# A change to a kernel

A Trainium2 kernel in raw Bass. Each change is traced through the code before it is run; then its result is given, and at the end why.

## The inputs

From the reference program:

~~~python
kernel_name = 'mk_rec_standalone_d1_rec_r8_06926e'
_drawn_inputs = setup_inputs
def setup_inputs(seed: int=0):
    np.random.seed(seed)
    _w = jnp.asarray
    def _rec_inputs():
        import jax
        import jax.numpy as jnp
        _rk = jax.random.key(seed)
        r_inputs = -0.000292821 + 1.00034 * jax.random.normal(jax.random.fold_in(_rk, 1), (1024, 32, 64), jnp.float32)
        return r_inputs
    r_inputs = _rec_inputs()
    def _L0_rec_setup():
        import jax, jax.numpy as jnp
        import numpy as np
        B, F_SIZE, DIM = (256, 32, 64)
        LAYER_SIZES = (128, 128)
        def _cin_forward(inputs, Ws, bs):
            batch, _, dim = inputs.shape
            x0 = inputs
            h = inputs
            finals = []
            n_layers = len(Ws)
            for i in range(n_layers):
                H = h.shape[1]
                M = x0.shape[1]
                z = jnp.einsum('bhd,bmd->bhmd', h, x0).reshape(batch, H * M, dim)
                out = jnp.einsum('bcd,oc->bod', z, Ws[i]) + bs[i][None, :, None]
                out = jax.nn.relu(out)
                size = Ws[i].shape[0]
                if i != n_layers - 1:
                    h = out[:, :size // 2, :]
                    finals.append(out[:, size // 2:, :])
                else:
                    finals.append(out)
            result = jnp.concatenate(finals, axis=1)
            return jnp.sum(result, axis=-1)
        key = jax.random.key(seed)
        k1, k2, k3 = jax.random.split(key, 3)
        inputs = jax.random.normal(k1, (B, F_SIZE, DIM), dtype=jnp.float32)
        W0 = jax.random.normal(k2, (128, F_SIZE * F_SIZE), dtype=jnp.float32) * 0.03
        b0 = jnp.zeros((128,), dtype=jnp.float32)
        W1 = jax.random.normal(k3, (128, 64 * F_SIZE), dtype=jnp.float32) * 0.03
        b1 = jnp.zeros((128,), dtype=jnp.float32)
        return {'inputs': inputs, 'W0': W0, 'b0': b0, 'W1': W1, 'b1': b1}
    _L0_rec_all = _L0_rec_setup()
    _L0_rec_in = {k: v for k, v in _L0_rec_all.items() if k in ('W0', 'b0', 'W1', 'b1')}
    del _L0_rec_all
    return {'r_inputs': r_inputs, 'L0_rec_W0': _L0_rec_in['W0'], 'L0_rec_b0': _L0_rec_in['b0'], 'L0_rec_W1': _L0_rec_in['W1'], 'L0_rec_b1': _L0_rec_in['b1']}
def setup_inputs(seed=0):
    import zlib
    import numpy as np
    out = dict(_drawn_inputs(seed))
    spreads = {'L0_rec_b0': (0.0, 0.1), 'L0_rec_b1': (0.0, 0.1)}
    factors = {}
    for name, (base, spread) in spreads.items():
        noise = np.random.default_rng([zlib.crc32(name.encode()), seed]).standard_normal(out[name].shape)
        drawn = base * np.exp(spread * noise) if base else spread * noise
        out[name] = jnp.asarray(drawn.astype(out[name].dtype))
    for name, factor in factors.items():
        out[name] = (out[name] * factor).astype(out[name].dtype)
    return out
~~~

## The kernel

This version passes the check below.

~~~python
from contextlib import ExitStack
import concourse.bass as bass
from concourse import mybir
F32 = mybir.dt.float32
F32R = mybir.dt.float32r
ALU = mybir.AluOpType
ACT = mybir.ActivationFunctionType
AX_X = mybir.AxisListType.X
P = 128
N = 512
H = 64
DIM = 64
BPC = N // DIM
BODY = 4
RING = 4
GPC = 5
LOADS = 3
SLABS = (4, 4, 4, 4, 3)
BY_POOL = (3, 3, 3, 3, 1)
BY_DVE = (0, 0, 0, 0, 1)
SPLIT = tuple(p + d for p, d in zip(BY_POOL, BY_DVE))
assert SPLIT[0:4] == (3, 3, 3, 3)
PAIRS = 40
COPY1, COPY2, COPY3 = [(0, 0, 40)], [(40, 0, 24), (104, 24, 16)], [(64, 0, 40)]
def past(count, n):
    return not isinstance(count, int) or count >= n
def build(nc, fields, spread, w0, w0swap, w1, takes, b0, b1, outT):
    S = fields.shape[1]
    CHUNKS = S // N
    BATCH = S // DIM
    assert CHUNKS % BODY == 0 and (BODY * GPC) % RING == 0
    with ExitStack() as ctx:
        def sb(name, shape, dt=F32):
            return ctx.enter_context(nc.sbuf_tensor(name, shape, dt))
        def ps(name, shape):
            return ctx.enter_context(nc.psum_tensor(name, shape, F32))
        def sem(name):
            return ctx.enter_context(nc.semaphore(name))
        qv = sb("qv", [P, BODY, 5, N])
        au = sb("au", [P, 2, 2, N])
        z = sb("z", [P, RING, 4, N])
        zh = sb("zh", [P, RING, 4, N], F32R)
        zl = sb("zl", [P, RING, 4, N], F32R)
        pair_h = sb("pair_h", [P, 2, N], F32R)
        pair_l = sb("pair_l", [P, N], F32R)
        staged_w1 = z[:, RING - 2].rearrange("p s n -> p (s n)").rearrange("p (s o) -> p s o", o=P)
        staged = z[:, RING - 1].rearrange("p s n -> p (s n)").rearrange("p (s o) -> p s o", o=P)
        staged_w0, staged_w0swap = staged[:, 0:5], staged[:, 5:10]
        w0f = sb("w0f", [P, 5, P])
        w0h = sb("w0h", [P, 5, P], F32R)
        w0l = sb("w0l", [P, 5, P], F32R)
        wuv_low = sb("wuv_low", [P, P])
        wuv = sb("wuv", [P, P], F32R)
        w1f = sb("w1f", [P, 4, P])
        w1h = sb("w1h", [P, 16, P], F32R)
        w1l = sb("w1l", [P, 16, P], F32R)
        takes_sb = sb("takes_sb", [P, 2])
        b0_sb = sb("b0_sb", [P, 1])
        b1_sb = sb("b1_sb", [P, 1])
        h = sb("h", [H, 2, N])
        p_sb = sb("p_sb", [P, 4, N])
        r1 = sb("r1", [P, N])
        sum0 = sb("sum0", [P, BATCH])
        sum1 = sb("sum1", [P, BATCH])
        p_ps = ps("p_ps", [P, 4, N])
        au_ps = ps("au_ps", [P, 2, N])
        out0 = ps("out0", [P, N])
        out1 = ps("out1", [P, N])
        w0_loaded = sem("w0_loaded")
        w1_loaded = sem("w1_loaded")
        x_loaded = [sem(f"x_loaded{s}") for s in range(BODY)]
        w0f_ready = sem("w0f_ready")
        w0h_ready = sem("w0h_ready")
        w0l_ready = sem("w0l_ready")
        w1h_ready = sem("w1h_ready")
        w1l_ready = sem("w1l_ready")
        au_ready = sem("au_ready")
        z_ready = sem("z_ready")
        zh_ready = sem("zh_ready")
        zl_pool_ready = sem("zl_pool_ready")
        zl_dve_ready = sem("zl_dve_ready")
        pair_ready = sem("pair_ready")
        pair_h_ready = sem("pair_h_ready")
        pair_l_ready = sem("pair_l_ready")
        group_done = sem("group_done")
        layer0_done = sem("layer0_done")
        h_ready = sem("h_ready")
        p_spread = sem("p_spread")
        p_ready = sem("p_ready")
        r1_ready = sem("r1_ready")
        sum0_ready = sem("sum0_ready")
        sum1_ready = sem("sum1_ready")
        stored = sem("stored")
        block = ctx.enter_context(nc.Block())
        def is_last(c, n=1):
            return isinstance(c, int) and c >= CHUNKS - n
        def group1(c, j):
            return c * GPC + 2 + j - is_last(c)
        def slot1(c, k, j):
            return (k * GPC + 2 + j - is_last(c)) % RING
        def group0(c):
            return c if isinstance(c, int) and c < 2 else (c - 2) * GPC + 6
        def slot0(c, k):
            return c % RING if isinstance(c, int) and c < 2 else ((k - 2) % BODY * GPC + 6) % RING
        def among1(c, j, slabs):
            has = [n > 0 for n in slabs]
            return 2 * has[4] + c * sum(has) + sum(has[:j + 1]) - (has[4] and is_last(c))
        def among0(c, slabs):
            has = [n > 0 for n in slabs]
            return (c + 1) * has[4] if isinstance(c, int) and c < 2 else 2 * has[4] + (c - 1) * sum(has)
        def run(eng, chunk):
            for k in range(BODY):
                chunk(k, k)
            with eng.Fori(BODY, CHUNKS - BODY, BODY) as base:
                for k in range(BODY):
                    chunk(base + k, k)
            for k in range(BODY):
                chunk(CHUNKS - BODY + k, k)
        def next_(k, n=1):
            return (k + n) % BODY
        @block.sync
        def _(sp):
            def load(c, k):
                if past(c, 2):
                    sp.wait_ge(au_ready, c - 1)
                sp.dma_start(au[:, k % 2], spread[0:2, :, bass.ds(c * N, N)].rearrange("a p n -> p a n")).then_inc(x_loaded[k], 16)
                if past(c, BODY):
                    sp.wait_ge(z_ready, (c - BODY) * GPC + 6)
                sp.dma_start(qv[:, k, 0:4], bass.AP(fields.tensor, c * N, [[0, 16], [4 * S, 8], [S, 4], [1, N]])).then_inc(x_loaded[k], 16)
                sp.dma_start(qv[:, k, 4], spread[2, :, bass.ds(c * N, N)]).then_inc(x_loaded[k], 16)
            def spread_h(c, k):
                sp.wait_ge(h_ready, c + 1)
                for i in range(4):
                    sp.dma_start(p_sb[:, i], h[i:H:4, k % 2].unsqueeze(1).to_broadcast([H // 4, 8, N])).then_inc(p_spread, 16)
            def chunk(c, k):
                load(c, k)
                if past(c, 2):
                    spread_h(c - 2, k % 2)
            sp.dma_start(staged_w0, w0).then_inc(w0_loaded, 16)
            sp.dma_start(staged_w0swap, w0swap).then_inc(w0_loaded, 16)
            run(sp, chunk)
            spread_h(CHUNKS - 2, 0)
            spread_h(CHUNKS - 1, 1)
            sp.wait_ge(sum0_ready, CHUNKS)
            sp.wait_ge(sum1_ready, CHUNKS)
            sp.dma_start(outT[0:64, :], sum0[H:P, :]).then_inc(stored, 16)
            sp.dma_start(outT[64:192, :], sum1[:, :]).then_inc(stored, 16)
            sp.wait_ge(stored, 32)
        @block.scalar
        def _(act):
            act.dma_start(takes_sb[:], takes).then_inc(w0_loaded, 16)
            act.dma_start(b0_sb[:], b0).then_inc(w0_loaded, 16)
            def fetch(c, k):
                act.wait_ge(x_loaded[k], 16 * LOADS * (c // BODY + 1))
                if past(c, 1):
                    act.wait_ge(pair_l_ready, 2 * c)
                nc.scalar.activation(au_ps[:], au[:, k % 2], ACT.Copy).then_inc(au_ready, 1)
            def high(j, group, slot):
                if SPLIT[j]:
                    act.wait_ge(z_ready, group + 1)
                    nc.scalar.activation(zh[:, slot, 0:SPLIT[j]], z[:, slot, 0:SPLIT[j]], ACT.Copy).then_inc(zh_ready, 1)
            def high_pair(c):
                act.wait_ge(pair_ready, c + 1)
                if past(c, 1):
                    act.wait_ge(layer0_done, c)
                nc.scalar.activation(pair_h[:], au_ps[:], ACT.Copy).then_inc(pair_h_ready, 1)
            def relu_h(c, k):
                act.wait_ge(layer0_done, c + 1)
                nc.scalar.activation(h[:, k % 2], out0[0:H], ACT.Relu, bias=b0_sb[0:H]).then_inc(h_ready, 1)
            def fetch_p(c):
                act.wait_ge(p_spread, 4 * 16 * (c + 1))
                if past(c, 1):
                    act.wait_ge(z_ready, group1(c - 1, 3) + 1)
                nc.scalar.activation(p_ps[:], p_sb[:], ACT.Copy).then_inc(p_ready, 1)
            def sums0(c):
                for b in range(BPC):
                    row = out0[H:P, b * DIM:(b + 1) * DIM]
                    last = nc.scalar.activation(row, row, ACT.Relu, bias=b0_sb[H:P],
                                                accum_out=sum0[H:P, bass.ds(c * BPC + b, 1)])
                last.then_inc(sum0_ready, 1)
            def relu1(c):
                act.wait_ge(group_done, group1(c, 3) + 1)
                if past(c, 1):
                    act.wait_ge(sum1_ready, c)
                nc.scalar.activation(r1[:], out1[:], ACT.Relu, bias=b1_sb[:]).then_inc(r1_ready, 1)
            fetch(0, 0)
            act.wait_ge(w0f_ready, 1)
            nc.scalar.activation(w0h[:], w0f[:], ACT.Copy).then_inc(w0h_ready, 1)
            high(4, group0(0), slot0(0, 0))
            high_pair(0)
            act.wait_ge(w1_loaded, 3 * 16)
            nc.scalar.activation(w1h[:], staged_w1, ACT.Copy).then_inc(w1h_ready, 1)
            fetch(1, 1)
            high(4, group0(1), slot0(1, 1))
            relu_h(0, 0)
            sums0(0)
            high_pair(1)
            fetch_p(0)
            def chunk(c, k):
                high(0, group1(c, 0), slot1(c, k, 0))
                if past(c, 1):
                    relu1(c - 1)
                high(1, group1(c, 1), slot1(c, k, 1))
                if not is_last(c):
                    relu_h(c + 1, next_(k))
                high(2, group1(c, 2), slot1(c, k, 2))
                if not is_last(c, 2):
                    fetch(c + 2, next_(k, 2))
                if not is_last(c):
                    sums0(c + 1)
                    fetch_p(c + 1)
                high(3, group1(c, 3), slot1(c, k, 3))
                if not is_last(c, 2):
                    high(4, group0(c + 2), slot0(c + 2, next_(k, 2)))
                    high_pair(c + 2)
            run(act, chunk)
            relu1(CHUNKS - 1)
        @block.gpsimd
        def _(pool):
            for dst, src in ((staged_w1, w1), (b1_sb[:], b1), (w1f[:], w1.rearrange("p (j i) o -> p j i o", i=4)[:, :, 3])):
                pool.dma_start(dst, src).then_inc(w1_loaded, 16)
            def low(j, highs, slot):
                if BY_POOL[j]:
                    pool.wait_ge(zh_ready, highs)
                    nc.gpsimd.tensor_tensor(zl[:, slot, 0:BY_POOL[j]], z[:, slot, 0:BY_POOL[j]],
                                            zh[:, slot, 0:BY_POOL[j]].bitcast(F32), ALU.subtract).then_inc(zl_pool_ready, 1)
            low(4, among0(0, SPLIT), slot0(0, 0))
            low(4, among0(1, SPLIT), slot0(1, 1))
            def chunk(c, k):
                for j in range(4):
                    low(j, among1(c, j, SPLIT), slot1(c, k, j))
                if not is_last(c, 2):
                    low(4, among0(c + 2, SPLIT), slot0(c + 2, next_(k, 2)))
            run(pool, chunk)
        @block.vector
        def _(dve):
            def products0(c, k):
                slot = slot0(c, k)
                dve.wait_ge(x_loaded[k], 16 * LOADS * (c // BODY + 1))
                dve.wait_ge(au_ready, c + 1)
                if past(c, 2):
                    dve.wait_ge(group_done, group0(c) - RING + 1)
                nc.vector.tensor_tensor(z[:, slot, 0:3], au_ps[:, 0].unsqueeze(1).to_broadcast([P, 3, N]), qv[:, k, 0:3], ALU.mult).then_inc(z_ready, 1)
            def products_pair(c, k):
                dve.wait_ge(z_ready, group0(c) + 1)
                nc.vector.tensor_tensor(au_ps[:], au_ps[:], qv[:, k, 3:5], ALU.mult).then_inc(pair_ready, 1)
            def products1(c, k, j):
                slot = slot1(c, k, j)
                if j == 0:
                    dve.wait_ge(p_ready, c + 1)
                if past(group1(c, j), RING):
                    dve.wait_ge(group_done, group1(c, j) - RING + 1)
                nc.vector.tensor_tensor(z[:, slot], p_ps[:], qv[:, k, j].unsqueeze(1).to_broadcast([P, 4, N]), ALU.mult).then_inc(z_ready, 1)
            def low(j, highs, slot):
                if BY_DVE[j]:
                    dve.wait_ge(zh_ready, highs)
                    some = slice(BY_POOL[j], SPLIT[j])
                    nc.vector.tensor_tensor(zl[:, slot, some], z[:, slot, some], zh[:, slot, some].bitcast(F32), ALU.subtract).then_inc(zl_dve_ready, 1)
            def low_pair(c):
                dve.wait_ge(pair_h_ready, c + 1)
                nc.vector.tensor_tensor(pair_h[64:64 + PAIRS, 1], au_ps[64:64 + PAIRS, 1], pair_h[64:64 + PAIRS, 1].bitcast(F32), ALU.subtract).then_inc(pair_l_ready, 1)
                nc.vector.tensor_tensor(pair_l[:], au_ps[:, 0], pair_h[:, 0].bitcast(F32), ALU.subtract).then_inc(pair_l_ready, 1)
            def sums1(c):
                dve.wait_ge(r1_ready, c + 1)
                nc.vector.tensor_reduce(sum1[:, bass.ds(c * BPC, BPC)], r1[:].rearrange("p (b d) -> p b d", d=DIM), AX_X, ALU.add).then_inc(sum1_ready, 1)
            dve.wait_ge(w0_loaded, 4 * 16)
            nc.vector.tensor_tensor(w0f[:], staged_w0, staged_w0swap, ALU.add).then_inc(w0f_ready, 1)
            products0(0, 0)
            products_pair(0, 0)
            dve.wait_ge(w0h_ready, 1)
            nc.vector.tensor_tensor(w0l[:], w0f[:], w0h[:].bitcast(F32), ALU.subtract).then_inc(w0l_ready, 1)
            dve.wait_ge(w0l_ready, 1)
            nc.vector.tensor_scalar(wuv_low[:], w0l[:, 4].bitcast(F32), takes_sb[:, 1:2], None, ALU.mult).then_inc(w0l_ready, 1)
            dve.wait_ge(w0l_ready, 2)
            nc.vector.scalar_tensor_tensor(wuv[:], w0h[:, 4].bitcast(F32), takes_sb[:, 0:1], wuv_low[:], ALU.mult, ALU.add).then_inc(w0l_ready, 1)
            low(4, among0(0, SPLIT), slot0(0, 0))
            low_pair(0)
            products0(1, 1)
            products_pair(1, 1)
            dve.wait_ge(w1h_ready, 1)
            nc.vector.tensor_tensor(w1l[:], staged_w1, w1h[:].bitcast(F32), ALU.subtract).then_inc(w1l_ready, 1)
            dve.wait_ge(w1l_ready, 1)
            def chunk(c, k):
                products1(c, k, 0)
                if not is_last(c):
                    low(4, among0(c + 1, SPLIT), slot0(c + 1, next_(k)))
                    low_pair(c + 1)
                products1(c, k, 1)
                low(0, among1(c, 0, SPLIT), slot1(c, k, 0))
                products1(c, k, 2)
                low(1, among1(c, 1, SPLIT), slot1(c, k, 1))
                products1(c, k, 3)
                low(2, among1(c, 2, SPLIT), slot1(c, k, 2))
                if past(c, 1):
                    sums1(c - 1)
                if not is_last(c, 2):
                    products0(c + 2, next_(k, 2))
                    products_pair(c + 2, next_(k, 2))
                low(3, among1(c, 3, SPLIT), slot1(c, k, 3))
            run(dve, chunk)
            sums1(CHUNKS - 1)
        @block.tensor
        def _(pe):
            def contract(out, slot, j, among, opens, closes, wf, wh, wl):
                if SPLIT[j]:
                    pe.wait_ge(zh_ready, among(SPLIT))
                for n in range(SPLIT[j]):
                    nc.tensor.matmul(out, wh(n), zh[:, slot, n], start=opens and n == 0, stop=False)
                    last = nc.tensor.matmul(out, wl(n), zh[:, slot, n], start=False, stop=False)
                for n in range(SPLIT[j], SLABS[j]):
                    last = nc.tensor.matmul(out, wf(n), z[:, slot, n], start=opens and n == 0, stop=closes and n == 3 and not SPLIT[j])
                if BY_DVE[j]:
                    pe.wait_ge(zl_dve_ready, among(BY_DVE))
                if BY_POOL[j]:
                    pe.wait_ge(zl_pool_ready, among(BY_POOL))
                for n in range(SPLIT[j]):
                    last = nc.tensor.matmul(out, wh(n), zl[:, slot, n], start=False, stop=closes and n == SPLIT[j] - 1)
                last.then_inc(group_done, 1)
            def contract0(c, k):
                if past(c, 1):
                    pe.wait_ge(h_ready, c)
                    pe.wait_ge(sum0_ready, c)
                pe.wait_ge(z_ready, group0(c) + 1)
                contract(out0[:], slot0(c, k), 4, lambda slabs: among0(c, slabs), True, False,
                         lambda n: w0f[:, n], lambda n: w0h[:, n], lambda n: w0l[:, n])
                pe.wait_ge(pair_h_ready, c + 1)
                nc.tensor.matmul(out0[:], w0h[:, 3], pair_h[:, 0], start=False, stop=False)
                nc.tensor.matmul(out0[:], w0l[:, 3], pair_h[:, 0], start=False, stop=False)
                pe.wait_ge(pair_l_ready, 2 * (c + 1))
                nc.tensor.matmul(out0[:], w0h[:, 3], pair_l[:], start=False, stop=False)
                nc.tensor.matmul(out0[:], wuv[:], pair_h[:, 1], start=False, stop=True).then_inc(layer0_done, 1)
            def contract1(c, k, j):
                if j == 0 and past(c, 1):
                    pe.wait_ge(r1_ready, c)
                pe.wait_ge(z_ready, group1(c, j) + 1)
                contract(out1[:], slot1(c, k, j), j, lambda slabs: among1(c, j, slabs), j == 0, j == 3,
                         lambda n: w1f[:, j], lambda n: w1h[:, 4 * j + n], lambda n: w1l[:, 4 * j + n])
            pe.wait_ge(w0h_ready, 1)
            pe.wait_ge(w0l_ready, 3)
            contract0(0, 0)
            contract0(1, 1)
            pe.wait_ge(w1_loaded, 3 * 16)
            pe.wait_ge(w1h_ready, 1)
            pe.wait_ge(w1l_ready, 1)
            def chunk(c, k):
                contract1(c, k, 0)
                contract1(c, k, 1)
                contract1(c, k, 2)
                contract1(c, k, 3)
                if not is_last(c, 2):
                    contract0(c + 2, next_(k, 2))
            run(pe, chunk)
def kernel(r_inputs, L0_rec_W0, L0_rec_b0, L0_rec_W1, L0_rec_b1):
    import numpy as np
    import concourse.bacc as bacc
    from concourse.bass_utils import run_bass_kernel_spmd
    x = np.asarray(r_inputs)
    B, M, D = x.shape
    fields = np.ascontiguousarray(np.transpose(x, (1, 0, 2))).reshape(M, B * D)
    pairs = np.array([(4 * k + i, 4 * k + j) for k in range(4) for i in range(4) for j in range(i, 4)])
    s, i, mb = (t.reshape(-1) for t in np.meshgrid(np.arange(4), np.arange(4), np.arange(8), indexing="ij"))
    block = np.where(s < 3, (mb + s + 1) % 8, 4 + mb % 4)
    fa = (4 * block + i)[:, None]
    fq = 4 * mb[:, None] + np.arange(4)[None, :]
    w0t = np.concatenate([np.asarray(L0_rec_W0).T, np.zeros((1, 128), np.float32)], axis=0)
    uv = np.zeros((P, 2), int)
    rows = np.full((P, 5), 1024)
    swapped = np.full((P, 5), 1024)
    rows[:, 0:4] = fa * 32 + fq
    swapped[:, 0:4] = np.where(block[:, None] != mb[:, None], fq * 32 + fa, 1024)
    takes = np.zeros((P, 2), np.float32)
    for part, copy in ((0, COPY1), (1, COPY2), (0, COPY3)):
        for first, pair, n in copy:
            u, v = pairs[pair:pair + n, 0], pairs[pair:pair + n, 1]
            uv[first:first + n] = pairs[pair:pair + n]
            rows[first:first + n, 4] = u * 32 + v
            swapped[first:first + n, 4] = np.where(u != v, v * 32 + u, 1024)
            takes[first:first + n, part] = 1
    w1 = np.asarray(L0_rec_W1).reshape(128, 16, 4, 8, 4).transpose(1, 3, 4, 2, 0).reshape(128, 16, 128)
    spread = fields[np.stack([fa[:, 0], uv[:, 0], uv[:, 1]])]
    arrays = {"fields": fields, "spread": spread, "w0": w0t[rows], "w0swap": w0t[swapped], "w1": w1, "takes": takes,
              "b0": np.asarray(L0_rec_b0).reshape(128, 1), "b1": np.asarray(L0_rec_b1).reshape(128, 1)}
    arrays = {name: np.ascontiguousarray(a) for name, a in arrays.items()}
    nc = bacc.Bacc("TRN2", target_bir_lowering=False, num_devices=1)
    args = [nc.dram_tensor(name, a.shape, mybir.dt.from_np(a.dtype), kind="ExternalInput").ap() for name, a in arrays.items()]
    outT = nc.dram_tensor("outT", (192, B), F32, kind="ExternalOutput").ap()
    build(nc, *args, outT)
    res = run_bass_kernel_spmd(nc, [arrays], core_ids=[0])
    return np.ascontiguousarray(res.results[0]["outT"].T)
~~~

## The check

Each version is built for the chip and then run in the instruction-level simulator with its race detector on. The run must end, and the outputs must be finite and agree with the reference within bounds. A version can fail by a data race, a semaphore race, a deadlock, NaN or inf, wrong values, a read of memory that it has not written, or a refusal by the build. The simulator fills memory that was never written with NaN and refuses most reads of bytes that still belong to an earlier tile.

## Change 1, to the kernel above

~~~diff
--- before.py
+++ after.py
@@ -12,9 +12,9 @@
 DIM = 64
 BPC = N // DIM
 BODY = 4
+LEAD = 3
 RING = 4
 GPC = 5
-LOADS = 3
 SLABS = (4, 4, 4, 4, 3)
 BY_POOL = (3, 3, 3, 3, 1)
 BY_DVE = (0, 0, 0, 0, 1)
@@ -58,9 +58,9 @@
         b0_sb = sb("b0_sb", [P, 1])
         b1_sb = sb("b1_sb", [P, 1])
         h = sb("h", [H, 2, N])
-        p_sb = sb("p_sb", [P, 4, N])
+        p_sb = sb("p_sb", [P, 2, 4, N])
         r1 = sb("r1", [P, N])
-        sum0 = sb("sum0", [P, BATCH])
+        sum0 = sb("sum0", [P, BATCH + BODY * BPC])
         sum1 = sb("sum1", [P, BATCH])
         p_ps = ps("p_ps", [P, 4, N])
         au_ps = ps("au_ps", [P, 2, N])
@@ -68,7 +68,8 @@
         out1 = ps("out1", [P, N])
         w0_loaded = sem("w0_loaded")
         w1_loaded = sem("w1_loaded")
-        x_loaded = [sem(f"x_loaded{s}") for s in range(BODY)]
+        qv_loaded = [sem(f"qv_loaded{s}") for s in range(BODY)]
+        au_loaded = [sem(f"au_loaded{s}") for s in range(BODY)]
         w0f_ready = sem("w0f_ready")
         w0h_ready = sem("w0h_ready")
         w0l_ready = sem("w0l_ready")
@@ -85,7 +86,7 @@
         group_done = sem("group_done")
         layer0_done = sem("layer0_done")
         h_ready = sem("h_ready")
-        p_spread = sem("p_spread")
+        p_spread = [sem(f"p_spread{s}") for s in range(2)]
         p_ready = sem("p_ready")
         r1_ready = sem("r1_ready")
         sum0_ready = sem("sum0_ready")
@@ -94,20 +95,22 @@
         block = ctx.enter_context(nc.Block())
         def is_last(c, n=1):
             return isinstance(c, int) and c >= CHUNKS - n
+        def leads(c):
+            return LEAD + (min(c, CHUNKS - LEAD) if isinstance(c, int) else c)
         def group1(c, j):
-            return c * GPC + 2 + j - is_last(c)
+            return 4 * c + leads(c) + j
         def slot1(c, k, j):
-            return (k * GPC + 2 + j - is_last(c)) % RING
+            return (group1(c, j) if isinstance(c, int) else k * GPC + LEAD + j) % RING
         def group0(c):
-            return c if isinstance(c, int) and c < 2 else (c - 2) * GPC + 6
+            return c if isinstance(c, int) and c < LEAD else c * GPC + 4 - 4 * LEAD
         def slot0(c, k):
-            return c % RING if isinstance(c, int) and c < 2 else ((k - 2) % BODY * GPC + 6) % RING
+            return (group0(c) if isinstance(c, int) else k * GPC + 4 - 4 * LEAD) % RING
         def among1(c, j, slabs):
             has = [n > 0 for n in slabs]
-            return 2 * has[4] + c * sum(has) + sum(has[:j + 1]) - (has[4] and is_last(c))
+            return leads(c) * has[4] + c * sum(has[:4]) + sum(has[:j + 1])
         def among0(c, slabs):
             has = [n > 0 for n in slabs]
-            return (c + 1) * has[4] if isinstance(c, int) and c < 2 else 2 * has[4] + (c - 1) * sum(has)
+            return (c + 1) * has[4] + (0 if isinstance(c, int) and c < LEAD else (c + 1 - LEAD) * sum(has[:4]))
         def run(eng, chunk):
             for k in range(BODY):
                 chunk(k, k)
@@ -123,27 +126,26 @@
             def load(c, k):
                 if past(c, 2):
                     sp.wait_ge(au_ready, c - 1)
-                sp.dma_start(au[:, k % 2], spread[0:2, :, bass.ds(c * N, N)].rearrange("a p n -> p a n")).then_inc(x_loaded[k], 16)
+                sp.dma_start(au[:, k % 2], spread[0:2, :, bass.ds(c * N, N)].rearrange("a p n -> p a n")).then_inc(au_loaded[k], 16)
                 if past(c, BODY):
-                    sp.wait_ge(z_ready, (c - BODY) * GPC + 6)
-                sp.dma_start(qv[:, k, 0:4], bass.AP(fields.tensor, c * N, [[0, 16], [4 * S, 8], [S, 4], [1, N]])).then_inc(x_loaded[k], 16)
-                sp.dma_start(qv[:, k, 4], spread[2, :, bass.ds(c * N, N)]).then_inc(x_loaded[k], 16)
+                    sp.wait_ge(z_ready, (c - BODY) * GPC + LEAD + 4)
+                sp.dma_start(qv[:, k, 0:4], bass.AP(fields.tensor, c * N, [[0, 16], [4 * S, 8], [S, 4], [1, N]])).then_inc(qv_loaded[k], 16)
+                sp.dma_start(qv[:, k, 4], spread[2, :, bass.ds(c * N, N)]).then_inc(qv_loaded[k], 16)
             def spread_h(c, k):
                 sp.wait_ge(h_ready, c + 1)
                 for i in range(4):
-                    sp.dma_start(p_sb[:, i], h[i:H:4, k % 2].unsqueeze(1).to_broadcast([H // 4, 8, N])).then_inc(p_spread, 16)
+                    sp.dma_start(p_sb[:, k % 2, i], h[i:H:4, k % 2].unsqueeze(1).to_broadcast([H // 4, 8, N])).then_inc(p_spread[k % 2], 16)
             def chunk(c, k):
                 load(c, k)
-                if past(c, 2):
-                    spread_h(c - 2, k % 2)
+                if past(c, 1):
+                    spread_h(c - 1, next_(k, -1))
             sp.dma_start(staged_w0, w0).then_inc(w0_loaded, 16)
             sp.dma_start(staged_w0swap, w0swap).then_inc(w0_loaded, 16)
             run(sp, chunk)
-            spread_h(CHUNKS - 2, 0)
-            spread_h(CHUNKS - 1, 1)
+            spread_h(CHUNKS - 1, BODY - 1)
             sp.wait_ge(sum0_ready, CHUNKS)
             sp.wait_ge(sum1_ready, CHUNKS)
-            sp.dma_start(outT[0:64, :], sum0[H:P, :]).then_inc(stored, 16)
+            sp.dma_start(outT[0:64, :], sum0[H:P, 0:BATCH]).then_inc(stored, 16)
             sp.dma_start(outT[64:192, :], sum1[:, :]).then_inc(stored, 16)
             sp.wait_ge(stored, 32)
         @block.scalar
@@ -151,7 +153,7 @@
             act.dma_start(takes_sb[:], takes).then_inc(w0_loaded, 16)
             act.dma_start(b0_sb[:], b0).then_inc(w0_loaded, 16)
             def fetch(c, k):
-                act.wait_ge(x_loaded[k], 16 * LOADS * (c // BODY + 1))
+                act.wait_ge(au_loaded[k], 16 * (c // BODY + 1))
                 if past(c, 1):
                     act.wait_ge(pair_l_ready, 2 * c)
                 nc.scalar.activation(au_ps[:], au[:, k % 2], ACT.Copy).then_inc(au_ready, 1)
@@ -167,11 +169,11 @@
             def relu_h(c, k):
                 act.wait_ge(layer0_done, c + 1)
                 nc.scalar.activation(h[:, k % 2], out0[0:H], ACT.Relu, bias=b0_sb[0:H]).then_inc(h_ready, 1)
-            def fetch_p(c):
-                act.wait_ge(p_spread, 4 * 16 * (c + 1))
+            def fetch_p(c, k):
+                act.wait_ge(p_spread[k % 2], 4 * 16 * (c // 2 + 1))
                 if past(c, 1):
                     act.wait_ge(z_ready, group1(c - 1, 3) + 1)
-                nc.scalar.activation(p_ps[:], p_sb[:], ACT.Copy).then_inc(p_ready, 1)
+                nc.scalar.activation(p_ps[:], p_sb[:, k % 2], ACT.Copy).then_inc(p_ready, 1)
             def sums0(c):
                 for b in range(BPC):
                     row = out0[H:P, b * DIM:(b + 1) * DIM]
@@ -195,24 +197,30 @@
             relu_h(0, 0)
             sums0(0)
             high_pair(1)
-            fetch_p(0)
+            fetch_p(0, 0)
+            fetch(2, 2)
+            high(4, group0(2), slot0(2, 2))
+            relu_h(1, 1)
+            sums0(1)
+            high_pair(2)
             def chunk(c, k):
                 high(0, group1(c, 0), slot1(c, k, 0))
                 if past(c, 1):
                     relu1(c - 1)
                 high(1, group1(c, 1), slot1(c, k, 1))
+                if not is_last(c, 2):
+                    relu_h(c + 2, next_(k, 2))
+                high(2, group1(c, 2), slot1(c, k, 2))
+                if not is_last(c, LEAD):
+                    fetch(c + LEAD, next_(k, LEAD))
+                if not is_last(c, 2):
+                    sums0(c + 2)
                 if not is_last(c):
-                    relu_h(c + 1, next_(k))
-                high(2, group1(c, 2), slot1(c, k, 2))
-                if not is_last(c, 2):
-                    fetch(c + 2, next_(k, 2))
-                if not is_last(c):
-                    sums0(c + 1)
-                    fetch_p(c + 1)
+                    fetch_p(c + 1, next_(k))
                 high(3, group1(c, 3), slot1(c, k, 3))
-                if not is_last(c, 2):
-                    high(4, group0(c + 2), slot0(c + 2, next_(k, 2)))
-                    high_pair(c + 2)
+                if not is_last(c, LEAD):
+                    high(4, group0(c + LEAD), slot0(c + LEAD, next_(k, LEAD)))
+                    high_pair(c + LEAD)
             run(act, chunk)
             relu1(CHUNKS - 1)
         @block.gpsimd
@@ -226,19 +234,20 @@
                                             zh[:, slot, 0:BY_POOL[j]].bitcast(F32), ALU.subtract).then_inc(zl_pool_ready, 1)
             low(4, among0(0, SPLIT), slot0(0, 0))
             low(4, among0(1, SPLIT), slot0(1, 1))
+            low(4, among0(2, SPLIT), slot0(2, 2))
             def chunk(c, k):
                 for j in range(4):
                     low(j, among1(c, j, SPLIT), slot1(c, k, j))
-                if not is_last(c, 2):
-                    low(4, among0(c + 2, SPLIT), slot0(c + 2, next_(k, 2)))
+                if not is_last(c, LEAD):
+                    low(4, among0(c + LEAD, SPLIT), slot0(c + LEAD, next_(k, LEAD)))
             run(pool, chunk)
         @block.vector
         def _(dve):
             def products0(c, k):
                 slot = slot0(c, k)
-                dve.wait_ge(x_loaded[k], 16 * LOADS * (c // BODY + 1))
+                dve.wait_ge(qv_loaded[k], 2 * 16 * (c // BODY + 1))
                 dve.wait_ge(au_ready, c + 1)
-                if past(c, 2):
+                if past(c, LEAD):
                     dve.wait_ge(group_done, group0(c) - RING + 1)
                 nc.vector.tensor_tensor(z[:, slot, 0:3], au_ps[:, 0].unsqueeze(1).to_broadcast([P, 3, N]), qv[:, k, 0:3], ALU.mult).then_inc(z_ready, 1)
             def products_pair(c, k):
@@ -277,14 +286,18 @@
             low_pair(0)
             products0(1, 1)
             products_pair(1, 1)
+            low(4, among0(1, SPLIT), slot0(1, 1))
+            low_pair(1)
             dve.wait_ge(w1h_ready, 1)
             nc.vector.tensor_tensor(w1l[:], staged_w1, w1h[:].bitcast(F32), ALU.subtract).then_inc(w1l_ready, 1)
             dve.wait_ge(w1l_ready, 1)
+            products0(2, 2)
+            products_pair(2, 2)
             def chunk(c, k):
                 products1(c, k, 0)
-                if not is_last(c):
-                    low(4, among0(c + 1, SPLIT), slot0(c + 1, next_(k)))
-                    low_pair(c + 1)
+                if not is_last(c, 2):
+                    low(4, among0(c + 2, SPLIT), slot0(c + 2, next_(k, 2)))
+                    low_pair(c + 2)
                 products1(c, k, 1)
                 low(0, among1(c, 0, SPLIT), slot1(c, k, 0))
                 products1(c, k, 2)
@@ -293,9 +306,9 @@
                 low(2, among1(c, 2, SPLIT), slot1(c, k, 2))
                 if past(c, 1):
                     sums1(c - 1)
-                if not is_last(c, 2):
-                    products0(c + 2, next_(k, 2))
-                    products_pair(c + 2, next_(k, 2))
+                if not is_last(c, LEAD):
+                    products0(c + LEAD, next_(k, LEAD))
+                    products_pair(c + LEAD, next_(k, LEAD))
                 low(3, among1(c, 3, SPLIT), slot1(c, k, 3))
             run(dve, chunk)
             sums1(CHUNKS - 1)
@@ -339,6 +352,7 @@
             pe.wait_ge(w0l_ready, 3)
             contract0(0, 0)
             contract0(1, 1)
+            contract0(2, 2)
             pe.wait_ge(w1_loaded, 3 * 16)
             pe.wait_ge(w1h_ready, 1)
             pe.wait_ge(w1l_ready, 1)
@@ -347,8 +361,8 @@
                 contract1(c, k, 1)
                 contract1(c, k, 2)
                 contract1(c, k, 3)
-                if not is_last(c, 2):
-                    contract0(c + 2, next_(k, 2))
+                if not is_last(c, LEAD):
+                    contract0(c + LEAD, next_(k, LEAD))
             run(pe, chunk)
 def kernel(r_inputs, L0_rec_W0, L0_rec_b0, L0_rec_W1, L0_rec_b1):
     import numpy as np
~~~

### Trace

1. The diff, in order.
 - Constants: `LEAD = 3` is new and `LOADS` goes.
 - Buffers: `p_sb` gains a second half; `sum0` gains `BODY * BPC` = 32 columns.
 - Semaphores: `x_loaded` becomes `qv_loaded[4]` and `au_loaded[4]`; `p_spread` becomes a pair.
 - Index helpers: `leads`, `group1`, `slot1`, `group0`, `slot0`, `among1`, `among0` are rewritten.
 - SP: new semaphores and z_ready constant in `load`; `spread_h` runs one chunk behind instead of two; the output slice is `sum0[H:P, 0:BATCH]`.
 - ACT: a third layer-0 chunk in the prologue; `relu_h`/`sums0` on c+2, `fetch`/`high_pair` on c+3.
 - Pool, DVE, PE: a third prologue chunk; layer 0 runs three ahead.

2. Group numbers. S = 65536, so CHUNKS = 128. Layer 0 takes groups 0, 1, 2. `group1(0, j)` = 3..6 and `group0(3)` = 15+4-12 = 7. For a middle c it gives 5c+3+j, then `group0(c+3)` = 5c+7. At c = 124, `group0(127)` = 627; at c = 125 `group1` = 628..631; at c = 126, 504+3+125 = 632. The sequence has no gap or repeat.

3. Slots. In the loop `base` is a multiple of 4, so 5·base vanishes mod 4. `slot1` gives (5k+3+j)%4, equal to group mod 4. `slot0(c+3, next_(k,3))` gives (5k'-8)%4 = k', and 5c-8 mod 4 is c mod 4. The tail uses integers directly. They agree.

4. Counts. `among1(c, j, SPLIT)` = leads + 4c + j+1 = group+1, and `among0(3, SPLIT)` = 4+4 = 8 = group 7 + 1. For BY_DVE the second term is times 0, leaving c+1, the number of layer-0 `low` calls. The symbolic `* has[4]` multiplies by a Python bool, which is an integer 1. The orders of `high` and both `low` calls match these counts.

5. Does the third layer-0 chunk collide with staging? `staged_w1 = z[:, RING - 2]` is slot 2, and group 2 now writes slot 2 with no group_done wait (`past(c, LEAD)` is false at 2). Its readers are ACT's `w1h` and DVE's `w1l`. DVE runs `wait_ge(w1h_ready, 1)`, the subtract, then `wait_ge(w1l_ready, 1)`, and only then `products0(2, 2)`. Both reads are complete; the DMA finished before `w1h`. Group 3 writes slot 3 over `staged_w0`, read only by the `w0f` add, whose completion is implied by `w0h_ready`. Closed.

6. Prologue liveness. SP order is load 0, load 1, spread 0, load 2, spread 1, load 3.
 - ACT `fetch(1,1)` waits pair_l_ready 2, from `low_pair(0)`.
 - `relu_h(0)` needs layer0_done 1, which releases spread 0, and `fetch_p(0,0)` follows.
 - `fetch(2,2)` needs load 2 (au_ready 1) and pair_l_ready 4. That is `low_pair(1)`, which DVE now issues before `w1l`, after zh_ready 2 and pair_h_ready 2; ACT has issued both.
 - `high(4, group0(2))` needs z_ready 3 from `products0(2,2)`, which needs au_ready 3. `relu_h(1,1)` needs layer0_done 2; contract0(1) waits h_ready 1 and sum0_ready 1, both earlier on ACT.
 - `high_pair(2)` needs pair_ready 3 and layer0_done 2.
 No cycle.

7. Chunk 0 continues. `products1(0,0)` needs p_ready 1, then DVE finishes `low_pair(2)`. `products1(0,3)` needs group_done 3, from contract0(2), which needs h_ready 2 and sum0_ready 2 from the ACT prologue. `relu_h(2)` needs layer0_done 3, following pair_l_ready 6. `fetch(3,3)` needs load 3, behind spread 1 and h_ready 2. `fetch_p(1,1)` needs p_spread[1] = 64 and z_ready 7. `products0(3)` waits group_done 4, contract1(0,0). All are issued earlier or on a free engine.

8. Middle trip c. `products1(c,0)` waits group_done 5c, groups of chunk c-1 already released. `products1(c,3)` waits 5c+3, contract0(c+2), which waits h_ready c+2 from `relu_h(c+1)` in ACT chunk c-1. `relu_h(c+2)` waits layer0_done c+3, whose last need is `low_pair(c+2)`, placed ahead of `products1(c,1)` on DVE. `fetch_p(c+1)` needs spread c+1, behind load(c+2), which waits au_ready c+1 and z_ready 5(c-2)+7, both past. Progress holds.

9. Is the qv refill safe? Load c waits z_ready (c-4)·5+7, which is `group1(c-4,3)`+1. The pair product of c-4 precedes it on DVE's queue. The au refill waits au_ready c-1, i.e. fetch(c-2) with the same half. Closed by those two lines.

10. Split semaphores. The old `fetch` waited for all three loads; now it waits only au_loaded, while DVE waits qv_loaded = 32·(c//4+1) before reading qv. The next increment on au_loaded[k] comes from load c+4 after au_ready c+3, after fetch(c) passed its wait. qv_loaded increments only after products1(c,3). The Trainium skill warns that DMAs sharing a semaphore can meet an early wait; here each wait demands the full total with no later DMA in flight.

11. `p_sb` and `h` halves. spread c+2 increments p_spread[c%2] and rewrites its half after h_ready c+3. ACT issues `relu_h(c+2)` in chunk c, after `fetch_p(c)` in chunk c-1; the skill calls ScalarE's queue strict FIFO. `relu_h(c+2)` overwrites h[c%2]; its readers, the spread-c DMAs, completed before `fetch_p(c)` passed 64·(c//2+1). Even the early chunks hold: `relu_h(2)` follows `fetch_p(0,0)`.

12. PSUM banks: 4+2+1+1 = 8, unchanged. out0: contract0(c+3) waits h_ready and sum0_ready c+3. au_ps: fetch waits pair_l_ready 2c; pair_h waits layer0_done c. p_ps: z_ready group1(c-1,3)+1. out1 is unchanged by the diff. Every cross-engine pair has a wait.

13. SBUF bytes: qv 40960, au 8192, z/zh/zl 98304, pairs 6144, w0 set 7680, wuv pair 1024, w1f/w1h/w1l 18432, small 16, h 4096, p_sb 16384, r1 2048, sum0 4224, sum1 4096. The total is 211600, against the skill's 224-16 KiB, about 208 KiB. There are about 1,200 bytes to spare, enough for modest padding.

14. Tail. `relu_h`/`sums0` reach 127 at c = 125; `fetch` reaches 127 at c = 124; `low_pair` reaches 127 at c = 125. `spread_h(127, 3)` uses half 1, as `fetch_p(127)` at k = 3 does. The top sum0 column is 1023, and the padding is never stored.

15. Weighing. No fault has appeared. The riskiest new access is `products0(2, 2)` writing slot 2 over `staged_w1`, closed by `dve.wait_ge(w1h_ready, 1)` and `dve.wait_ge(w1l_ready, 1)`. Remaining doubt lies in the narrow SBUF margin. The forecast is a pass.

Verdict before the run: it passes the check (chance of passing: 88 in 100).

### Result

The version passed the check.

## Why change 1 passed

A near version failed with a data race:

~~~text
RaceCondition: Single-core race (core 0)
WRITE(qv) without proper synchronization with prior op READ(qv) which is DVE instruction #24, but this WRITE is only synchronized with DVE instructions through #23. The current op is SDMA packets on HWDGE queue of SP (qSPDynamicHW) engines 0,1,2,3,4,5,6,7,8,9,10,11,12,13,14,15 (#27 on engine 0).
Prior Instruction I-1227 : DVE TensorTensor wait:S[group_done]>=3 out=[dt.float32@z_set+4096:[[8192, 128], [1, 2048]]] in=[dt.float32@p_ps_set:[[2048, 128], [1, 2048]], dt.float32@qv_set+1536:[[10240, 128], [0, 4], [1, 512]]] op=AluOpType.mult  update:S[z_ready]++1
[cut]
~~~

From that version to this one:

~~~diff
--- before.py
+++ after.py
@@ -129,5 +129,5 @@
                 sp.dma_start(au[:, k % 2], spread[0:2, :, bass.ds(c * N, N)].rearrange("a p n -> p a n")).then_inc(au_loaded[k], 16)
                 if past(c, BODY):
-                    sp.wait_ge(z_ready, (c - BODY) * GPC + 6)
+                    sp.wait_ge(z_ready, (c - BODY) * GPC + LEAD + 4)
                 sp.dma_start(qv[:, k, 0:4], bass.AP(fields.tensor, c * N, [[0, 16], [4 * S, 8], [S, 4], [1, N]])).then_inc(qv_loaded[k], 16)
                 sp.dma_start(qv[:, k, 4], spread[2, :, bass.ds(c * N, N)]).then_inc(qv_loaded[k], 16)
~~~

The weakest place is the refill of `qv`. In this version layer 0 runs three chunks ahead, so `group1(c, j)` is 4c + `leads(c)` + j, with `leads(c)` = c+3 before the tail, and the last product of chunk c-4 is group 5(c-4)+6. That product, `products1(c - 4, k, 3)`, still reads `qv[:, k, 3]`. The refill is right only if SP waits for one more than that group: `sp.wait_ge(z_ready, (c - BODY) * GPC + LEAD + 4)`, which is 5(c-4)+7.

The near version kept `+ 6`. For load 4 this meant z_ready 6, met by group 5, `products1(0, 0, 2)`. Counting DVE's instructions from `w0f` makes that #23 and `products1(0, 0, 3)` #24, the pair of numbers in the message. The prior read fits: `qv_set+1536` is k 0, j 3; `z_set+4096` is slot 2, group 6; its wait `group_done>=3` is 6-4+1. So the DMA could write `qv` while #24 read it.

In the kernel before the change `+ 6` was right, because `group1(c, 3)` was 5c+5. The rule comes from the code and the message: the wait must count past the buffer's last reader. One wait covers all five `qv` slabs, since products0 and the pair product come earlier on DVE.

On a chip. No chip run of this version is shown, and a pass in the simulator leaves that open.

The trace in hindsight. The forecast was right. Step 9 decided it: it gave load c's threshold as 5(c-4)+7, equal to `group1(c-4,3)`+1, the count that the near version missed by one. Step 2 supplied the group numbers behind it. Recounting gives the same group numbers, slots, `among` counts, 8 banks, 211600 bytes and about 1,200 spare. The words "enough for modest padding" in step 13 were a guess about allocation; the pass settles that the build found space. It also settles, for the simulator only, the doubt over `staged_w1` in step 5 and the prologue order in steps 6 and 7.

To carry over. When a software pipeline's lead changes and groups are renumbered, recompute each constant in a wait that frees a buffer from the new number of that buffer's last reader. Here that was `z_ready` for `qv`, where an old `+ 6` fell one short.
